# A change to a kernel

A Trainium2 kernel in raw Bass. Each change is traced through the code before it is run; then its result is given, and at the end why.

## The inputs

From the reference program:

~~~python
kernel_name = 'mk_cond_seq_d4_seqx_r4_a5e1bf'
~~~

The reference program's inputs, by name, type and shape:

~~~text
x: float32 [8, 512, 256]
cond_256: float32 [8, 64]
L0_cond_norm_w: float32 [256, 64]
L0_cond_up_w: float32 [2048, 256]
L0_cond_down_w: float32 [256, 1024]
L1_cond_Wd: float32 [128, 256]
L1_cond_bd: float32 [128]
L1_cond_Wu: float32 [256, 128]
L1_cond_bu: float32 [256]
L1_cond_Wdd: float32 [32768, 64]
L1_cond_bdd: float32 [32768]
L1_cond_Wdu: float32 [32768, 64]
L1_cond_bdu: float32 [32768]
L2_cond_attn_gamma_w: float32 [256, 64]
L2_cond_attn_beta_w: float32 [256, 64]
L2_cond_W_q: float32 [256, 256]
L2_cond_W_k: float32 [256, 256]
L2_cond_W_v: float32 [256, 256]
L2_cond_W_o: float32 [256, 256]
L2_cond_attn_alpha_w: float32 [256, 64]
L2_cond_ffn_gamma_w: float32 [256, 64]
L2_cond_ffn_beta_w: float32 [256, 64]
L2_cond_gate_w: float32 [1024, 256]
L2_cond_hidden_w: float32 [1024, 256]
L2_cond_out_w: float32 [256, 1024]
L2_cond_out_b: float32 [256]
L2_cond_ffn_alpha_w: float32 [256, 64]
L3_cond_weight: float32 [256]
L3_cond_bias: float32 [256]
L3_cond_lin_w: float32 [256, 64]
L3_cond_lin_b: float32 [256]
~~~

## The kernel

This version passes the check below. Parts that the changes do not touch are left out, as marked.

~~~python
from contextlib import ExitStack
import concourse.bass as bass
from concourse import mybir
F32 = mybir.dt.float32
F32R = mybir.dt.float32r
BF16 = mybir.dt.bfloat16
ACT = mybir.ActivationFunctionType
ALU = mybir.AluOpType
AX = mybir.AxisListType.X
P = 128
NB, L, D = 8, 512, 256
KD = D // P
C = 64
FF = 1024
KF = FF // P
BN = 128
# ... lines 17 to 19 left out
KT = L // P
NT = NB * KT
# ... lines 22 to 29 left out
MAGIC = 12582912.0
NCHUNK = NB
# ... lines 32 to 45 left out
def build(nc, x, xT, condT, cond_w, vec, up_wT, down_wT, gen_w, gen_base, gen_bias,
          wqT, wkT, wvT, woT, gate_wT, hid_wT, out_wT, outT):
    ctx = ExitStack()
    with ctx:
# ... lines 50 to 58 left out
        xres = sb(ctx, "xres", [P, NB, KD, L])
        gen = sb(ctx, "gen", [P, NB, 512])
        cv = sb(ctx, "cv", [P, 8, KD, NB])
# ... lines 62 to 65 left out
        mean_w = sb(ctx, "mean_w", [P, P])
# ... lines 67 to 85 left out
def all_stages(nc, ctx, sb, pb, sem, x, xT, condT, cond_w, vec, up_wT, down_wT,
# ... lines 87 to 89 left out
    with ctx:
        cond_diag = sb(ctx, "cond_diag", [P, 2, NB])
        ident = sb(ctx, "ident", [P, P])
        ident_b = sb(ctx, "ident_b", [P, P], BF16)
        ones = sb(ctx, "ones", [P, P])
        ssq = sb(ctx, "ssq", [P, NT])
        rms = sb(ctx, "rms", [P, NT])
        r0 = sb(ctx, "r0", [P, NT])
# ... lines 98 to 103 left out
        wrec = sb(ctx, "wrec", [P, 1])
# ... lines 105 to 111 left out
        first = -(-nc.sbuf_base // 32) * 32
        sb(ctx, "arena", [P, (EARLY + LATE + first - nc.sbuf_base) // 4])
        place = [first, first + EARLY + LATE]
        def at(name, shape, dtype=F32):
# ... lines 116 to 125 left out
        chunk = [at(f"chunk{i}", [P, 8, L]) for i in range(2)]
        up_raw = chunk[0][:].rearrange("p a b -> p (a b)").rearrange("p (k n) -> p k n", k=KD)
        down_raw = chunk[1][:].rearrange("p a b -> p (a b)")[:, 0:KF * D]
        gen_out = [at(f"gen_out{i}", [P, L]) for i in range(ROUNDS)]
        bias = at("bias", [P, 512])
        condw = at("condw", [C, 8, D])
# ... lines 132 to 155 left out
        xtok = shared[:].rearrange("p (b t d) -> p b t d", b=NB, t=KT)
        up_hi = at("up_hi", [P, KD, 2 * FF], F32R)
        up_lo = at("up_lo", [P, KD, 2 * FF], F32R)
# ... lines 159 to 166 left out
        dq = at("dq", [P, KF, D], BF16)
        x1 = at("x1", [P, D])
        sq = at("sq", [P, D])
# ... lines 170 to 195 left out
        fsq = at("fsq", [P, KD, L])
        silu = [shared[:, n * L:(n + 1) * L] for n in range(2)]
        p_f = shared[:, 2 * L:3 * L]
        xsum = shared[:, 3 * L:4 * L]
        rstd = shared[:, 4 * L:5 * L]
# ... lines 201 to 204 left out
        with ExitStack() as banks:
            gate_ps = pb(banks, "gate_ps", [P, FF])
            val_ps = pb(banks, "val_ps", [P, FF])
# ... lines 208 to 213 left out
        av_ps = pb(ctx, "av_ps", [P, L])
        misc = pb(ctx, "misc_ps", [P, L])
        fgate_ps = [mx_ps[n][:] for n in range(2)]
# ... lines 217 to 224 stand in the diff
            "wv av_zeroed minus vaug_ones raw_hi raw_lo setup "
            "x1_hi x1_lo g_hi g_lo l1d_ps dn_f dn_hi dn_lo l1u_ps x2 sqa addA suma_ps lna rn "
# ... lines 227 to 229 left out
            "sqf addF sumf_ps lnf rf").split()}
        ring = [sem(ctx, f"b_ring{g}_loaded") for g in range(NG)]
# ... lines 232 to 238 stand in the diff
            return slice(c, c + 512)
        def round_of(n):
# ... lines 241 to 280 left out
        def normalise_heads(engine, eng, f):
# ... lines 282 to 284 left out
            engine.tensor_tensor(opk[:], opk[:], hf[:], ALU.mult).then_inc(S["on"], 1)
        def low_heads(engine, eng, f):
            wait(eng, "on_hi", f + 1)
            engine.tensor_tensor(m_lo[:], opk[:], m_hi[:].bitcast(F32), ALU.subtract).then_inc(S["on_lo"], 1)
# ... lines 289 to 298 left out
        stat = (av_ps, misc)
# ... lines 300 to 302 left out
        def wait_ffn(eng, name, count):
            if not (isinstance(count, int) and count <= 0):
                eng.wait_ge(F[name], count)
        PIECES = [(0, 0), (0, 1), (1, 0), (1, 1), (2, 0), (2, 1)]
        def piece(n, half):
            raw = raw_w[n][:].rearrange("p (k n) -> p k n", k=KF if n == 2 else KD)
            if n == 2:
                rows = slice(half * KF // 2, (half + 1) * KF // 2)
                return raw[:, rows], out_hi[half][:], out_lo[:, rows]
            c = slice(half * FF // 2, (half + 1) * FF // 2)
            hi, lo = ((gate_hi, gate_lo), (hid_hi, hid_lo))[n]
            return raw[:, :, c], hi[:, :, c], lo[:, :, c]
# ... lines 315 to 338 stand in the diff
                if cc == 4:
                    sp.wait_ge(A["x1"], 2 * KT)
# ... lines 341 to 343 left out
            for half in range(2):
                sp.dma_start(gen[:, :, half * 256:(half + 1) * 256],
                             gen_dram[half].rearrange("b p n -> p b n")).then_inc(A["gen_loaded"], 16)
            def load_ring(b, g):
                if isinstance(b, int) and b == 0:
                    sp.wait_ge(A["val_done"], NT)
# ... lines 350 to 467 left out
            for b, par, makes, ends in batches(sp):
                if ends:
                    sp.wait_ge(F["fin"], KD * b)
                    sp.dma_start(outT[bass.ds(b - 1, 1)].rearrange("a (k p) t -> p (a k) t", p=P), x_all(b - 1)) \
                        .then_inc(F["stored"], 16)
            for hh, cs in halves:
                sp.wait_ge(F["fin"], KD * (NB + hh))
                sp.dma_start(outT[NB - 1].rearrange("(k p) t -> p k t", p=P)[:, :, cs], xres[:, NB - 1, :, cs]) \
                    .then_inc(F["stored"], 16)
# ... lines 477 to 493 stand in the diff
            def sub(out, a, b):
                return nc.gpsimd.tensor_tensor(out, a, b, ALU.subtract)
# ... lines 496 to 501 left out
            def step(j, has_a, has_p, has_b, has_f, i):
# ... lines 503 to 528 left out
                if i == 12 and has_a:
                    wait(pool, "sqa", a + 1)
                    nc.gpsimd.tensor_tensor(tmp[:], hf[:, 0], hf[:, 1], ALU.add).then_inc(S["addA"], 1)
                if i == 14 and has_f:
# ... lines 533 to 535 left out
                    nc.gpsimd.tensor_tensor(tmp[:], hf[:, 0], hf[:, 1], ALU.add).then_inc(S["addF"], 1)
# ... lines 537 to 539 left out
                if i == NH - 1 and has_a:
                    wait_apart(pool, "rn", a + 1, (S["mx_zeroed"], 2))
                    if has_f:
# ... lines 543 to 548 stand in the diff
                    w_hi[w][:].rearrange("p k n -> p (k n)").bitcast(F32)).then_inc(S["raw_lo"], 1)
            opening(step)(0, NH - 1)
            pool.wait_ge(A["down"], NT)
# ... lines 552 to 555 left out
            for i in range(NH):
# ... lines 557 to 568 stand in the diff
            def up_high(n):
                act.wait_ge(A[f"up{n}_loaded"], 16)
                nc.scalar.activation(up_hi[:, :, up_cols(n)], up_raw[:, :, up_cols(n)], ACT.Copy) \
                    .then_inc(A["up_hi"], 1)
            def squares(n0, n1):
                for n in range(n0, n1):
                    if n:
                        act.wait_ge(A["sq_chain"], n)
                    nc.scalar.activation(sq[:], xtok[:, n // KT, n % KT], ACT.Square,
                                         accum_out=ssq[:, n:n + 1]).then_inc(A["sq_chain"], 1)
            def roots(n0, n1):
                act.wait_ge(A["sq_chain"], n1)
# ... lines 581 to 600 stand in the diff
                        .then_inc(A["cvx"], 1)
# ... lines 602 to 606 left out
            def evac_x1T(n, b, t):
                act.wait_ge(A["x1T_ps"], n + 1)
                nc.scalar.activation(xres[:, bass.ds(b, 1), :, t * P:(t + 1) * P]
# ... lines 610 to 630 left out
            def evac_heads(b, g):
# ... lines 632 to 634 left out
                copy(oaug[g % 2][:], av_ps[:]).then_inc(S["oaug"], 1)
# ... lines 636 to 723 left out
            for i in range(NB // 2):
                first, last = i == 0, i == NB // 2 - 1
                for c in range(2):
                    for t in range(KT):
# ... lines 728 to 731 left out
                        if not first or u >= 2:
                            evac_qT(n - 2)
# ... lines 734 to 740 stand in the diff
                                             scale=r0[:, bass.ds(n, 1)]).then_inc(A["gelu"], 1)
                        if first and u == 0:
# ... lines 743 to 745 left out
                            nc.scalar.activation(xs_hi[1 - c][:], xs_f[:], ACT.Copy).then_inc(A["xs_hi"], 1)
# ... lines 747 to 757 stand in the diff
                            high_weights("o")
# ... lines 759 to 762 left out
            evac_qT(NT - 2)
            evac_x1T(NT - 3, NB - 1, 1)
            upto(0, 6)
            evac_qT(NT - 1)
            evac_x1T(NT - 2, NB - 1, 2)
# ... lines 768 to 773 left out
            for b, par, makes, ends in batches(act):
                for f in range(KF):
# ... lines 776 to 784 left out
                    if f == 4 and ends:
                        wait_ffn(act, "d", b)
                        nc.scalar.activation(fsq[:], d[:], ACT.Square).then_inc(F["sq"], 1)
# ... lines 788 to 791 left out
                    if f == 2 and makes:
                        for k in range(KD):
                            wait_ffn(act, "t", KD * b + k + 1)
                            nc.scalar.activation(x_of(b, k), x_of(b, k), ACT.Identity,
                                                 bias=afob[:, k, bass.ds(b, 1)]).then_inc(F["xb"], 1)
# ... lines 797 to 803 stand in the diff
                    if f == 7 and ends:
                        wait_ffn(act, "e", b)
                        for k in range(KD):
                            nc.scalar.activation(x_of(b - 1, k), d[:, k], ACT.Identity, scale=w2[:, k:k + 1],
                                                 bias=c3[:, k, bass.ds(b - 1, 1)]).then_inc(F["fin"], 1)
            for hh, cs in halves:
                wait_ffn(act, "d", NB + hh)
# ... lines 811 to 817 stand in the diff
            for hh, cs in halves:
                wait_ffn(act, "e", NB + hh)
                for k in range(KD):
                    nc.scalar.activation(xres[:, NB - 1, k, cs], d[:, k, cs], ACT.Identity, scale=w2[:, k:k + 1],
                                         bias=c3[:, k, NB - 1:NB]).then_inc(F["fin"], 1)
        @block.vector
        def _(dve):
            def scaled_x(b):
                if isinstance(b, int):
                    if b < 2:
                        dve.wait_ge(A[f"xT{b}_loaded"], 16)
                    else:
                        dve.wait_ge(A["xT_loaded"], 16 * (NB - 2))
# ... lines 831 to 833 left out
                for k in range(KD):
                    ins = nc.vector.tensor_scalar(
                        xs_f[:, k], xres[:, bass.ds(b, 1), k].rearrange("p a t -> p (a t)"),
                        cv[:, C_NORM, k, bass.ds(b, 1)], None, ALU.mult)
                ins.then_inc(A["xs_f"], 1)
            def low_x(b, par):
                dve.wait_ge(A["xs_hi"], b + 1)
                if not (isinstance(b, int) and b < 2):
                    dve.wait_ge(A["val_done"], 4 * (b - 1))
# ... lines 843 to 880 stand in the diff
                                               op0=ALU.mult, op1=ALU.add).then_inc(A["basev"], 1)
                dve.wait_ge(A["basev"], 1)
                dve.wait_ge(A["cvx"], KD)
                nc.vector.tensor_tensor(w2[:], vecs[:, V_W], vecs[:, V_W], ALU.mult)
                for k in range(KD):
                    nc.vector.tensor_scalar(c3[:, k], tb[:, k], vecs[:, V_B, k:k + 1], vecs[:, V_W, k:k + 1],
                                            ALU.add, ALU.mult).then_inc(A["c3"], 1)
                    nc.vector.tensor_scalar(afob[:, k], cv[:, C_AF, k], vecs[:, V_OB, k:k + 1], None, ALU.mult)
# ... lines 889 to 891 left out
            def residual(n, b, t):
# ... lines 893 to 895 left out
                nc.vector.scalar_tensor_tensor(
                    out=x1[:], in0=y_ps[:, 0:D], scalar=deq[:, t:t + 1],
                    in1=xtok[:, bass.ds(b, 1), t].rearrange("p a d -> p (a d)"),
                    op0=ALU.mult, op1=ALU.add).then_inc(A["x1"], 1)
            def generated(b):
                if b == 0:
                    dve.wait_ge(A["gen_loaded"], 32)
                nc.vector.scalar_tensor_tensor(out=gen[:, b], in0=gen[:, b], scalar=0.1, in1=base[:],
                                               op0=ALU.mult, op1=ALU.add).then_inc(A["gend"], 1)
# ... lines 905 to 909 left out
            def step(j, has_a, has_p, has_b, has_f, i):
                a, p, b, f = j + 1, j, j - 1, j - 2
                def take_maxima(tiles):
                    if has_max(i, has_p, has_b):
                        mb, h = head_of(j, i)
                        for qt in tiles:
                            wait(dve, "mx_ready", KT * (NH * mb + h) + qt + 1)
# ... lines 917 to 921 left out
                if 2 <= i < 6 and has_p:
                    m = i - 2
                    wait(dve, "qk_hi", 4 * p + m + 1)
                    nc.vector.tensor_tensor(stage[m % 2][:, 1], misc[:], stage[m % 2][:, 0].bitcast(F32),
                                            ALU.subtract).then_inc(S["qk_lo"], 1)
                if i in (10, 11) and has_a:
                    k = i - 10
                    wait(dve, "l1u_ps", KD * a + k + 1)
                    nc.vector.scalar_tensor_tensor(out=x_of(a, k), in0=misc[:],
                                                   scalar=vecs[:, V_BU, k:k + 1], in1=x_of(a, k),
                                                   op0=ALU.add, op1=ALU.add).then_inc(S["x2"], 1)
                if i in (12, 13) and has_f:
                    k = i - 12
                    wait(dve, "op_ps", KD * f + k + 1)
                    nc.vector.scalar_tensor_tensor(out=x_of(f, k), in0=misc[:],
                                                   scalar=cv[:, C_AA, k, bass.ds(f, 1)], in1=x_of(f, k),
                                                   op0=ALU.mult, op1=ALU.add).then_inc(S["x3"], 1)
# ... lines 939 to 944 left out
            for i in range(NB // 2):
                first, last = i == 0, i == NB // 2 - 1
                for c in range(2):
                    for t in range(KT):
                        u = 4 * c + t
                        n = 8 * i + u
                        if not first or u >= 2:
                            m = u - 2
                            residual(n - 2, (2 * i + m // KT) if m >= 0 else 2 * i - 1, m % KT)
                        if n in DVE_PLAN:
# ... lines 955 to 961 stand in the diff
                        dve.wait_ge(A["h"], n + 1)
# ... lines 963 to 967 left out
                        nc.vector.reciprocal(arc[:], amax[:]).then_inc(A["qchain"], 1)
                        nc.vector.tensor_scalar(deq[:, t:t + 1], amax[:], wdq[:], None, ALU.mult)
                        dve.wait_ge(A["qchain"], 5 * n + 3)
                        nc.vector.tensor_scalar(asc[:], arc[:], 127.0, None, ALU.mult).then_inc(A["qchain"], 1)
                        dve.wait_ge(A["qchain"], 5 * n + 4)
                        nc.vector.tensor_scalar(rnd[:], h[:], asc[:], MAGIC, ALU.mult, ALU.add) \
                            .then_inc(A["qchain"], 1)
                        dve.wait_ge(A["qchain"], 5 * n + 5)
                        if not first or u:
# ... lines 977 to 989 stand in the diff
                            low_x(2 * i + c + 1, 1 - c)
                        if 20 <= n < 20 + NB:
                            generated(n - 20)
            residual(NT - 2, NB - 1, 2)
            upto(0, 9)
            residual(NT - 1, NB - 1, 3)
            upto(0, NH - 1)
            dve.wait_ge(A["x1T"], NT)
            nc.vector.memset(av_ps[:], 0.0).then_inc(S["av_zeroed"], 1)
            def normalise(b, par, stage):
                if stage == 0:
                    wait(dve, "rf", b + 1)
                    for k in range(KD):
                        nc.vector.scalar_tensor_tensor(out=tn[:, k], in0=x_of(b, k),
                                                       scalar=cv[:, C_GF, k, bass.ds(b, 1)],
                                                       in1=gen[:, bass.ds(b, 1)].rearrange("p a n -> p (a n)"),
                                                       op0=ALU.mult, op1=ALU.mult).then_inc(F["t"], 1)
                if stage == 1:
                    for k in range(KD):
                        wait_ffn(dve, "t", KD * b + k + 1)
                        nc.vector.tensor_scalar(ffn_hi[par][:, k], tn[:, k], cv[:, C_BF, k, bass.ds(b, 1)], None,
                                                ALU.add).then_inc(F["h"], 1)
                if stage == 2:
                    for k in range(KD):
                        wait_ffn(dve, "h", 2 * KD * b + k + 1)
                        nc.vector.scalar_tensor_tensor(out=ffn_lo[par][:, k], in0=tn[:, k],
                                                       scalar=cv[:, C_BF, k, bass.ds(b, 1)],
                                                       in1=ffn_hi[par][:, k].bitcast(F32),
                                                       op0=ALU.add, op1=ALU.subtract).then_inc(F["h"], 1)
# ... lines 1019 to 1028 left out
            for turn in iterations(dve):
                for i in range(NH):
                    step(*turn, i)
                    if isinstance(turn[0], int) and turn[0] == NB:
                        for n in {11: (0, 1), 12: (2,), 13: (3,)}.get(i, ()):
                            split_weights(n)
                        if i == 14:
                            wait(dve, "st_ready", 2 * (NH * (NB - 1) + GH * 3))
                            wait(dve, "vaug", KT * NB)
# ... lines 1038 to 1042 left out
            for b, par, makes, ends in batches(dve):
                for f in range(KF):
# ... lines 1045 to 1057 left out
                    if f == 1 and ends:
                        wait_ffn(dve, "out_step", KF * b)
                        for k in range(KD):
                            wait_ffn(dve, "xb", KD * (b - 1) + k + 1)
                            nc.vector.scalar_tensor_tensor(out=x_of(b - 1, k), in0=fout_ps[k],
                                                           scalar=cv[:, C_AF, k, bass.ds(b - 1, 1)],
                                                           in1=x_of(b - 1, k), op0=ALU.mult, op1=ALU.add) \
                                .then_inc(F["x4"], 1)
# ... lines 1066 to 1078 stand in the diff
                    if f in (2, 4, 5) and not (isinstance(b, int) and b == NB - 1):
                        normalise(b + 1, 1 - par, (2, 4, 5).index(f))
            for hh, cs in halves:
                wait_ffn(dve, "out_step", KF * NB)
                for k in range(KD):
                    wait_ffn(dve, "xb", KD * (NB - 1) + k + 1)
                    nc.vector.scalar_tensor_tensor(out=xres[:, NB - 1, k, cs], in0=fout_ps[k][:, cs],
                                                   scalar=cv[:, C_AF, k, NB - 1:NB],
                                                   in1=xres[:, NB - 1, k, cs], op0=ALU.mult, op1=ALU.add) \
# ... lines 1088 to 1102 stand in the diff
        @block.tensor
        def _(pe):
            def cond_products(m0, m1):
                for m in range(m0, m1):
                    for k in range(KD):
                        o = (m * KD + k) * NB
                        ins = nc.tensor.matmul(gen_ps[:, o:o + NB], condw[:, m, k * P:(k + 1) * P],
# ... lines 1110 to 1122 stand in the diff
                nc.tensor.matmul(gen_ps[:, 256:257], ones[:], wabs[:], start=True, stop=True) \
                    .then_inc(A["wsum"], 1)
# ... lines 1125 to 1131 stand in the diff
                    for s, (k, a, w) in enumerate(steps):
                        ins = nc.tensor.matmul(ps[:, half * 512:(half + 1) * 512],
                                               a[:, k, t * P:(t + 1) * P], w[:, k, o:o + 512],
                                               start=s == 0, stop=s == len(steps) - 1)
                return ins
# ... lines 1137 to 1150 left out
            def transpose_x1(n):
# ... lines 1152 to 1154 left out
                for k in range(KD):
                    ins = nc.tensor.transpose(x1T_ps[:, k, 0:P], x1[:, k * P:(k + 1) * P], ident[:])
                ins.then_inc(A["x1T_ps"], 1)
            def generate(cc, r, c):
# ... lines 1159 to 1164 stand in the diff
                for ct in range(4):
                    ins = nc.tensor.matmul(gen_ps[32 * ct:32 * ct + 2 * NB, :],
                                           cond_diag[:].rearrange("p a b -> p (a b)"), chunk[c][:, 4 * r + ct],
# ... lines 1168 to 1189 left out
            def step(j, has_a, has_p, has_b, has_f, i):
# ... lines 1191 to 1286 left out
                if i == 13 and has_a:
                    take_misc("lna", a + 1)
                    wait(pe, "addA", a + 1)
                    nc.tensor.matmul(misc[:], mean_w[:], tmp[:], start=True, stop=True).then_inc(S["suma_ps"], 1)
                if i == 14 and has_f:
                    take_misc("lnf", f + 1)
                    wait(pe, "addF", f + 1)
                    nc.tensor.matmul(misc[:], mean_w[:], tmp[:], start=True, stop=True).then_inc(S["sumf_ps"], 1)
            upto = opening(step)
            free[:] = []
            for i in range(NB // 2):
                first = i == 0
                for c in range(2):
                    for t in range(KT):
# ... lines 1301 to 1303 left out
                            pe.wait_ge(A["xs"], 2 * i + c + 1)
                        if not first or u:
# ... lines 1306 to 1313 stand in the diff
                        if (n, "gate") in PE_PLAN:
# ... lines 1315 to 1323 stand in the diff
                            transpose_x1(n - 2)
                        if round_of(n):
# ... lines 1326 to 1329 left out
            down(NT - 2)
            upto(0, 6)
            transpose_q(NT - 1)
# ... lines 1333 to 1362 left out
            for b, par, makes, ends in batches(pe):
                rows = (lambda k: ffn_hi[par][:, k], lambda k: ffn_lo[par][:, k])
                for f in range(KF):
# ... lines 1366 to 1374 left out
                                                   lambda k: hid_lo[:, k, f * P:(f + 1) * P]),
                                rows, range(KD)).then_inc(F["hid_done"], 1)
# ... lines 1377 to 1387 stand in the diff
                        if isinstance(b, int) and b == 0 and g in (0, KF // 2):
                            wait_ffn(pe, "w_lo", 5 if g == 0 else 6)
                        if f == 2:
                            wait_ffn(pe, "x4", KD * b)
# ... lines 1392 to 1397 left out
            for g in (KF - 2, KF - 1):
                wait_ffn(pe, "p_lo", KF * (NB - 1) + g + 1)
                for k in range(KD):
                    ins = ffn_product(fout_ps[k], (lambda _: out_hi[1][:, g - KF // 2, k * P:(k + 1) * P],
                                                   lambda _: out_lo[:, g, k * P:(k + 1) * P]),
                                      (lambda _: p_hi[g % 4][:], lambda _: p_lo[g % 4][:]), range(1),
# ... lines 1404 to 1414 stand in the diff
    from concourse.bass_utils import run_bass_kernel_spmd
# ... lines 1416 to 1422 left out
    cond_w = np.stack([t(a[n]) for n in (
# ... lines 1424 to 1426 left out
    up = a["L1_cond_Wdu"].reshape(D, BN, C).transpose(2, 1, 0).reshape(C, BN * D)
    gen_w = np.concatenate([down, up]).reshape(P, NCHUNK, 8, L).transpose(1, 0, 2, 3)
# ... lines 1429 to 1448 left out
~~~

## The check

Each version is built for the chip and then run in the instruction-level simulator with its race detector on. The run must end, and the outputs must be finite and agree with the reference within bounds. A version can fail by a data race, a semaphore race, a deadlock, NaN or inf, wrong values, a read of memory that it has not written, or a refusal by the build. The simulator fills memory that was never written with NaN and refuses most reads of bytes that still belong to an earlier tile.

## Change 1, to the kernel above

~~~diff
--- before.py
+++ after.py
@@ -217,8 +217,8 @@
         fhid_ps = [st_ps[n][:, 0] for n in range(2)]
         fout_ps = [st_ps[n][:, 1] for n in range(2)]
         A = {n: sem(ctx, "a_" + n) for n in (
-            "up0_loaded up1_loaded up2_loaded up3_loaded down_loaded norm_loaded small_loaded cond_zeroed cond_loaded xT0_loaded xT1_loaded x0_loaded xT_loaded x_loaded "
-            "chunk0_loaded chunk1_loaded base_loaded consts ident up_hi up_lo down_abs wsum wq_chain down_q "
+            "up0_loaded up1_loaded up2_loaded up3_loaded xb1_loaded down_loaded norm_loaded small_loaded cond_zeroed cond_loaded xT0_loaded xT1_loaded x0_loaded xT_loaded x_loaded "
+            "chunk0_loaded chunk1_loaded base_loaded consts up_hi up_lo up_lo_p down_abs wsum wq_chain down_q "
             "cond_ps cv cvx c3 sq_chain ssq r0sq r0 xs_f xs_hi xs gate_done gelu val_done h qchain q "
             "qT_ps qT down x1 x1T_ps x1T gen_zeroed gen_ps gen gen0_stored gen1_stored gen_loaded gend basev").split()}
         S = {n: sem(ctx, "b_" + n) for n in (
@@ -232,7 +232,7 @@
         mrow = [sem(ctx, f"b_mrow{g}_loaded") for g in range(NG)]
         F = {n: sem(ctx, "c_" + n) for n in (
             "w_hi w_lo t h gate_done silu hid_done pf p_hi p_lo out_step "
-            "xb x4 xsum mean d sq sqsum var ln rstd e fin stored").split()}
+            "xb x4 added stat d sq ln rstd e fin stored").split()}
         block = ctx.enter_context(nc.Block())
         def up_cols(n):
             c = (n + 2) % 4 * 512
@@ -315,24 +315,36 @@
         ending = flags(NB + 1)
         @block.sync
         def _(sp):
-            sp.dma_start(xres[:, 0], xT[0].rearrange("(k p) t -> p k t", p=P)).then_inc(A["xT0_loaded"], 16)
-            for n in range(4):
+            def load_up(n):
                 c = up_cols(n)
                 sp.dma_start(up_raw[:, :, c], up_wT[:, c].rearrange("(k p) n -> p k n", p=P)) \
                     .then_inc(A[f"up{n}_loaded"], 16)
-            sp.dma_start(xtok[:, 0], x[0].rearrange("(t p) d -> p t d", p=P)).then_inc(A["x0_loaded"], 16)
+            def load_xT(b):
+                sp.dma_start(xres[:, b], xT[b].rearrange("(k p) t -> p k t", p=P)) \
+                    .then_inc(A[f"xT{b}_loaded" if b < 2 else "xT_loaded"], 16)
+            def load_x(b):
+                sp.dma_start(xtok[:, b], x[b].rearrange("(t p) d -> p t d", p=P)) \
+                    .then_inc(A[("x0_loaded", "xb1_loaded")[b] if b < 2 else "x_loaded"], 16)
+            load_up(0)
+            load_xT(0)
+            for n in range(1, 4):
+                load_up(n)
+            load_x(0)
             sp.dma_start(down_raw.rearrange("p (k n) -> p k n", k=KF),
                          down_wT.rearrange("(k p) n -> p k n", p=P)).then_inc(A["down_loaded"], 16)
-            for b in range(1, NB):
-                sp.dma_start(xres[:, b], xT[b].rearrange("(k p) t -> p k t", p=P)) \
-                    .then_inc(A["xT1_loaded" if b == 1 else "xT_loaded"], 16)
-                sp.dma_start(xtok[:, b], x[b].rearrange("(t p) d -> p t d", p=P)).then_inc(A["x_loaded"], 16)
+            load_xT(1)
+            load_x(1)
+            sp.wait_ge(A["up_lo"], 2)
+            sp.wait_ge(A["up_lo_p"], 2)
+            sp.dma_start(chunk[0][:], gen_w[0]).then_inc(A["chunk0_loaded"], 16)
             sp.dma_start(base[:], gen_base).then_inc(A["base_loaded"], 16)
             sp.dma_start(bias[:], gen_bias).then_inc(A["base_loaded"], 16)
-            sp.wait_ge(A["up_lo"], 4)
-            sp.dma_start(chunk[0][:], gen_w[0]).then_inc(A["chunk0_loaded"], 16)
+            for b in range(2, NB):
+                load_xT(b)
             sp.wait_ge(A["down_q"], 1)
             sp.dma_start(chunk[1][:], gen_w[1]).then_inc(A["chunk1_loaded"], 16)
+            for b in range(2, NB):
+                load_x(b)
             for cc in range(2, NCHUNK):
                 sp.wait_ge(A["gen_ps"], ROUNDS * (cc - 1))
                 sp.dma_start(chunk[cc % 2][:], gen_w[cc]).then_inc(A[f"chunk{cc % 2}_loaded"], 16)
@@ -477,17 +489,16 @@
             sp.wait_ge(F["stored"], 16 * (NB + 1))
         @block.gpsimd
         def _(pool):
-            nc.gpsimd.memset(cond_diag[:], 0.0).then_inc(A["cond_zeroed"], 1)
             nc.gpsimd.memset(ones[:], 1.0).then_inc(A["consts"], 1)
             nc.gpsimd.memset(mean_w[:], 1.0 / D).then_inc(A["consts"], 1)
             nc.gpsimd.memset(eps6[:], 1e-6).then_inc(A["consts"], 1)
             nc.gpsimd.memset(eps5[:], 1e-5).then_inc(A["consts"], 1)
-            nc.gpsimd.memset(ident[:], 0.0).then_inc(A["ident"], 1)
-            nc.gpsimd.memset(ident_b[:], 0.0).then_inc(A["ident"], 1)
-            pool.wait_ge(A["ident"], 2)
+            nc.gpsimd.memset(ident[:], 0.0).then_inc(A["consts"], 1)
+            nc.gpsimd.memset(ident_b[:], 0.0).then_inc(A["consts"], 1)
+            pool.wait_ge(A["consts"], 6)
             for m in (ident, ident_b):
                 nc.gpsimd.affine_select(out=m[:], in_=m[:], compare_op=ALU.not_equal, fill=1.0, base=0,
-                                        pattern=[[-1, P]], channel_multiplier=1).then_inc(A["ident"], 1)
+                                        pattern=[[-1, P]], channel_multiplier=1).then_inc(A["consts"], 1)
             nc.gpsimd.memset(dens[:], -1.0).then_inc(S["minus"], 1)
             for m in mx:
                 nc.gpsimd.memset(m[:], 0.0).then_inc(S["mx_zeroed"], 1)
@@ -543,6 +554,16 @@
                         wait_apart(pool, "addF", f + 1, (S["mx_zeroed"], 2))
                     for k in range(KD):
                         nc.gpsimd.tensor_tensor(hf[:, k], x_of(a, k), rn[:], ALU.mult).then_inc(S["t"], 1)
+            for n in (1, 3):
+                pool.wait_ge(A["up_hi"], n + 1)
+                nc.gpsimd.tensor_tensor(up_lo[:, :, up_cols(n)], up_raw[:, :, up_cols(n)],
+                                        up_hi[:, :, up_cols(n)].bitcast(F32), ALU.subtract).then_inc(A["up_lo_p"], 1)
+            pool.wait_ge(A["wq_chain"], 4)
+            nc.gpsimd.tensor_scalar(down_raw, down_raw, MAGIC, -1.0, ALU.subtract, ALU.max) \
+                .then_inc(A["wq_chain"], 1)
+            pool.wait_ge(A["wq_chain"], 5)
+            nc.gpsimd.tensor_scalar(dq[:].rearrange("p k n -> p (k n)"), down_raw, 1.0, None, ALU.min) \
+                .then_inc(A["down_q"], 1)
             for n, w in enumerate("qko"):
                 wait(pool, "raw_hi", n + 1)
                 sub(w_lo[w][:].rearrange("p k n -> p (k n)"), shared[:, n * 512:(n + 1) * 512],
@@ -557,12 +578,11 @@
                 step(*ending, i)
         @block.scalar
         def _(act):
+            act.dma_start(cond_diag[0:C, 0, :], condT).then_inc(A["cond_loaded"], 16)
             act.dma_start(condw[:, 0], cond_w[0]).then_inc(A["norm_loaded"], 16)
-            act.wait_ge(A["cond_zeroed"], 1)
-            act.dma_start(cond_diag[0:C, 0, :], condT).then_inc(A["cond_loaded"], 16)
-            act.dma_start(cond_diag[C:2 * C, 1, :], condT).then_inc(A["cond_loaded"], 16)
+            act.dma_start(condw[:, 1:8], cond_w[1:8].rearrange("m c d -> c m d")).then_inc(A["small_loaded"], 16)
+            act.dma_start(cond_diag[C:2 * C, 1, :], condT).then_inc(A["small_loaded"], 16)
             act.dma_start(vecs[:], vec).then_inc(A["small_loaded"], 16)
-            act.dma_start(condw[:, 1:8], cond_w[1:8].rearrange("m c d -> c m d")).then_inc(A["small_loaded"], 16)
             def copy_cond(m0, m1):
                 nc.scalar.activation(cv[:, m0:m1].rearrange("p m k b -> p (m k b)"),
                                      gen_ps[:, m0 * KD * NB:m1 * KD * NB], ACT.Copy).then_inc(A["cv"], 1)
@@ -581,20 +601,20 @@
                 act.wait_ge(A["consts"], 4)
                 nc.scalar.activation(rms[:, n0:n1], ssq[:, n0:n1], ACT.Sqrt,
                                      bias=eps6[:], scale=1.0 / D).then_inc(A["r0sq"], 1)
+            up_high(0)
             act.wait_ge(A["cond_ps"], 1)
             copy_cond(0, 1)
-            up_high(0)
+            up_high(1)
             act.wait_ge(A["xs_f"], 1)
             nc.scalar.activation(xs_hi[0][:], xs_f[:], ACT.Copy).then_inc(A["xs_hi"], 1)
-            up_high(1)
+            up_high(2)
+            up_high(3)
+            act.wait_ge(A["cond_ps"], 2)
+            copy_cond(1, 8)
             act.wait_ge(A["x0_loaded"], 16)
             squares(0, KT)
             roots(0, KT)
-            up_high(2)
-            up_high(3)
             def later_condition():
-                act.wait_ge(A["cond_ps"], 2)
-                copy_cond(1, 8)
                 act.wait_ge(A["cv"], 2)
                 for k in range(KD):
                     nc.scalar.activation(tb[:, k], cv[:, C_LIN, k], ACT.Tanh, bias=vecs[:, V_LB, k:k + 1]) \
@@ -734,7 +754,7 @@
                         if not first or u >= 3:
                             evac_x1T(n - 3, (2 * i + (u - 3) // KT) if u >= 3 else 2 * i - 1, (t - 3) % KT)
                         act.wait_ge(A["gate_done"], n + 1)
-                        act.wait_ge(A["r0"], 1 if first and u < 4 else 2)
+                        act.wait_ge(A["r0"], 1 + u // KT if first else 3)
                         if not first or u:
                             act.wait_ge(A["h"], n)
                         nc.scalar.activation(gelu[:], gate_ps[:], ACT.Gelu,
@@ -747,11 +767,15 @@
                         if round_of(n - 1):
                             store_round(*round_of(n - 1))
                         if first and u == 2:
-                            act.wait_ge(A["x_loaded"], 16 * (NB - 1))
-                            squares(KT, 4 * KT)
-                        if first and u == 3:
-                            squares(4 * KT, NT)
-                            roots(KT, NT)
+                            act.wait_ge(A["xb1_loaded"], 16)
+                            squares(KT, 2 * KT)
+                            roots(KT, 2 * KT)
+                        if first and u == 5:
+                            act.wait_ge(A["x_loaded"], 16 * (NB - 2))
+                            squares(2 * KT, 5 * KT)
+                        if first and u == 6:
+                            squares(5 * KT, NT)
+                            roots(2 * KT, NT)
                         if n == 18:
                             high_weights("qk")
                         if n == 19:
@@ -797,7 +821,7 @@
                     if f == 4 and ends:
                         if not (isinstance(b, int) and b == 1):
                             nc.scalar.preload_act_table_set("natural_log_exp_and_others")
-                        wait_ffn(act, "var", b)
+                        wait_ffn(act, "stat", 2 * b)
                         nc.scalar.activation(rstd, av_ps[:], ACT.Ln, bias=eps5[:]).then_inc(F["ln"], 1)
                         wait_ffn(act, "ln", b)
                         nc.scalar.activation(rstd, rstd, ACT.Exp, scale=-0.5).then_inc(F["rstd"], 1)
@@ -811,7 +835,7 @@
                 nc.scalar.activation(fsq[:, :, cs], d[:, :, cs], ACT.Square).then_inc(F["sq"], 1)
             nc.scalar.preload_act_table_set("natural_log_exp_and_others")
             for hh, cs in halves:
-                wait_ffn(act, "var", NB + hh)
+                wait_ffn(act, "stat", 2 * NB + 1 + hh)
                 nc.scalar.activation(rstd[:, cs], stat[hh][:, cs], ACT.Ln, bias=eps5[:]).then_inc(F["ln"], 1)
                 wait_ffn(act, "ln", NB + hh)
                 nc.scalar.activation(rstd[:, cs], rstd[:, cs], ACT.Exp, scale=-0.5).then_inc(F["rstd"], 1)
@@ -843,38 +867,32 @@
                 nc.vector.tensor_tensor(xs_lo[par][:], xs_f[:], xs_hi[par][:].bitcast(F32),
                                         ALU.subtract).then_inc(A["xs"], 1)
             nc.vector.memset(gen_ps[:], 0.0).then_inc(A["gen_zeroed"], 1)
+            nc.vector.memset(cond_diag[0:C, 1, :], 0.0).then_inc(A["cond_zeroed"], 1)
+            nc.vector.memset(cond_diag[C:2 * C, 0, :], 0.0).then_inc(A["cond_zeroed"], 1)
             dve.wait_ge(A["cv"], 1)
             nc.vector.tensor_scalar(cv[:, C_NORM], cv[:, C_NORM], 1.0, None, ALU.add).then_inc(A["c3"], 1)
             dve.wait_ge(A["c3"], 1)
             scaled_x(0)
-            for n in range(4):
+            for n in (0, 2):
                 dve.wait_ge(A["up_hi"], n + 1)
                 nc.vector.tensor_tensor(up_lo[:, :, up_cols(n)], up_raw[:, :, up_cols(n)],
                                         up_hi[:, :, up_cols(n)].bitcast(F32), ALU.subtract).then_inc(A["up_lo"], 1)
                 if n == 0:
                     low_x(0, 0)
-                if n == 1:
-                    dve.wait_ge(A["r0sq"], 1)
-                    nc.vector.reciprocal(r0[:, 0:KT], rms[:, 0:KT]).then_inc(A["r0"], 1)
             dve.wait_ge(A["down_loaded"], 16)
             nc.vector.tensor_reduce(wabs[:], down_raw, AX, ALU.add, apply_absolute_value=True) \
                 .then_inc(A["down_abs"], 1)
+            dve.wait_ge(A["r0sq"], 1)
+            nc.vector.reciprocal(r0[:, 0:KT], rms[:, 0:KT]).then_inc(A["r0"], 1)
             dve.wait_ge(A["wsum"], 1)
             nc.vector.tensor_scalar(wmean[:], gen_ps[:, 256:257], 1.0 / (D * FF), 1e-5, ALU.mult, ALU.max) \
                 .then_inc(A["wq_chain"], 1)
             dve.wait_ge(A["wq_chain"], 1)
             nc.vector.reciprocal(wrec[:], wmean[:]).then_inc(A["wq_chain"], 1)
             nc.vector.tensor_scalar(wdq[:], wmean[:], 1.0 / 127.0, None, ALU.mult).then_inc(A["wq_chain"], 1)
-            def quantise_down():
-                dve.wait_ge(A["wq_chain"], 3)
-                nc.vector.tensor_scalar(down_raw, down_raw, wrec[:], MAGIC, ALU.mult, ALU.add) \
-                    .then_inc(A["wq_chain"], 1)
-                dve.wait_ge(A["wq_chain"], 4)
-                nc.vector.tensor_scalar(down_raw, down_raw, MAGIC, -1.0, ALU.subtract, ALU.max) \
-                    .then_inc(A["wq_chain"], 1)
-                dve.wait_ge(A["wq_chain"], 5)
-                nc.vector.tensor_scalar(dq[:].rearrange("p k n -> p (k n)"), down_raw, 1.0, None, ALU.min) \
-                    .then_inc(A["down_q"], 1)
+            dve.wait_ge(A["wq_chain"], 3)
+            nc.vector.tensor_scalar(down_raw, down_raw, wrec[:], MAGIC, ALU.mult, ALU.add) \
+                .then_inc(A["wq_chain"], 1)
             def later_constants():
                 dve.wait_ge(A["base_loaded"], 32)
                 nc.vector.scalar_tensor_tensor(out=base[:], in0=bias[:], scalar=0.1, in1=base[:],
@@ -955,7 +973,7 @@
                             upto(*DVE_PLAN[n])
                         dve.wait_ge(A["val_done"], n + 1)
                         dve.wait_ge(A["gelu"], n + 1)
-                        dve.wait_ge(A["r0"], 1 if first and u < 4 else 2)
+                        dve.wait_ge(A["r0"], 1 + u // KT if first else 3)
                         nc.vector.scalar_tensor_tensor(out=h[:], in0=val_ps[:], scalar=r0[:, bass.ds(n, 1)],
                                                        in1=gelu[:], op0=ALU.mult, op1=ALU.mult) \
                             .then_inc(A["h"], 1)
@@ -977,13 +995,14 @@
                             dve.wait_ge(A["qT_ps"], n)
                         nc.vector.tensor_scalar(q[:], rnd[:], MAGIC, 127.0, ALU.subtract, ALU.min) \
                             .then_inc(A["q"], 1)
-                        if first and u == 0:
-                            quantise_down()
                         if first and u == 2:
                             later_constants()
                         if first and u == 3:
                             dve.wait_ge(A["r0sq"], 2)
-                            nc.vector.reciprocal(r0[:, KT:NT], rms[:, KT:NT]).then_inc(A["r0"], 1)
+                            nc.vector.reciprocal(r0[:, KT:2 * KT], rms[:, KT:2 * KT]).then_inc(A["r0"], 1)
+                        if first and u == 7:
+                            dve.wait_ge(A["r0sq"], 3)
+                            nc.vector.reciprocal(r0[:, 2 * KT:NT], rms[:, 2 * KT:NT]).then_inc(A["r0"], 1)
                         if t == 0 and not (last and c):
                             scaled_x(2 * i + c + 1)
                         if t == 1 and not (last and c):
@@ -1066,13 +1085,13 @@
                     if f == 2 and ends:
                         wait_ffn(dve, "x4", KD * b)
                         nc.vector.tensor_tensor(xsum, x_of(b - 1, 0), x_of(b - 1, 1), ALU.add) \
-                            .then_inc(F["xsum"], 1)
+                            .then_inc(F["added"], 1)
                     if f == 3 and ends:
-                        wait_ffn(dve, "mean", b)
+                        wait_ffn(dve, "stat", 2 * b - 1)
                         nc.vector.tensor_tensor(d[:], x_all(b - 1), both(av_ps[:]), ALU.subtract).then_inc(F["d"], 1)
                     if f == 4 and ends:
                         wait_ffn(dve, "sq", b)
-                        nc.vector.tensor_tensor(xsum, fsq[:, 0], fsq[:, 1], ALU.add).then_inc(F["sqsum"], 1)
+                        nc.vector.tensor_tensor(xsum, fsq[:, 0], fsq[:, 1], ALU.add).then_inc(F["added"], 1)
                     if f == 6 and ends:
                         wait_ffn(dve, "rstd", b)
                         nc.vector.tensor_tensor(d[:], d[:], both(rstd), ALU.mult).then_inc(F["e"], 1)
@@ -1088,15 +1107,15 @@
                         .then_inc(F["x4"], 1)
                 wait_ffn(dve, "x4", KD * (NB + hh))
                 nc.vector.tensor_tensor(xsum[:, cs], xres[:, NB - 1, 0, cs], xres[:, NB - 1, 1, cs], ALU.add) \
-                    .then_inc(F["xsum"], 1)
+                    .then_inc(F["added"], 1)
             wait_ffn(dve, "fin", KD * (NB - 1))
             for hh, cs in halves:
-                wait_ffn(dve, "mean", NB + hh)
+                wait_ffn(dve, "stat", 2 * NB - 1 + hh)
                 nc.vector.tensor_tensor(d[:, :, cs], xres[:, NB - 1, :, cs], both(stat[hh][:, cs]), ALU.subtract) \
                     .then_inc(F["d"], 1)
             for hh, cs in halves:
                 wait_ffn(dve, "sq", NB + hh)
-                nc.vector.tensor_tensor(xsum[:, cs], fsq[:, 0, cs], fsq[:, 1, cs], ALU.add).then_inc(F["sqsum"], 1)
+                nc.vector.tensor_tensor(xsum[:, cs], fsq[:, 0, cs], fsq[:, 1, cs], ALU.add).then_inc(F["added"], 1)
             for hh, cs in halves:
                 wait_ffn(dve, "rstd", NB + hh)
                 nc.vector.tensor_tensor(d[:, :, cs], d[:, :, cs], both(rstd[:, cs]), ALU.mult).then_inc(F["e"], 1)
@@ -1110,13 +1129,13 @@
                                                cond_diag[0:C, 0, :], start=True, stop=True)
                 ins.then_inc(A["cond_ps"], 1)
             pe.wait_ge(A["norm_loaded"], 16)
-            pe.wait_ge(A["cond_loaded"], 32)
+            pe.wait_ge(A["cond_loaded"], 16)
             pe.wait_ge(A["gen_zeroed"], 1)
             cond_products(0, 1)
-            def setup_products():
-                pe.wait_ge(A["cv"], 1)
-                pe.wait_ge(A["small_loaded"], 32)
-                cond_products(1, 8)
+            pe.wait_ge(A["small_loaded"], 48)
+            pe.wait_ge(A["cv"], 1)
+            cond_products(1, 8)
+            def weight_sum():
                 pe.wait_ge(A["cv"], 2)
                 pe.wait_ge(A["down_abs"], 1)
                 pe.wait_ge(A["consts"], 4)
@@ -1125,7 +1144,9 @@
             def up(ps, col, par, t, split=None):
                 for half in range(2):
                     if split is not None:
-                        pe.wait_ge(A["up_lo"], split + half)
+                        pe.wait_ge(A["up_lo_p" if half else "up_lo"], split)
+                        if (split, half) == (2, 1):
+                            weight_sum()
                     o = col + half * 512
                     steps = [(k, a, w) for k in range(KD)
                              for a, w in hi_lo_passes((xs_hi[par], xs_lo[par]), (up_hi, up_lo))]
@@ -1159,6 +1180,7 @@
                 if r == 0:
                     pe.wait_ge(A[f"chunk{c}_loaded"], 16 * (cc // 2 + 1))
                 if isinstance(cc, int) and cc == 0 and r == 0:
+                    pe.wait_ge(A["cond_zeroed"], 2)
                     pe.wait_ge(A["wq_chain"], 1)
                 else:
                     pe.wait_ge(A["gen"], ROUNDS * cc + r)
@@ -1306,8 +1328,8 @@
                             pe.wait_ge(A["gelu"], n)
                         up(gate_ps, FF, c, t, 1 if first and not u else None).then_inc(A["gate_done"], 1)
                         if first and u == 0:
-                            pe.wait_ge(A["ident"], 4)
-                        if first and u == 1:
+                            pe.wait_ge(A["consts"], 8)
+                        if first and u == 2:
                             pe.wait_ge(A["down_q"], 1)
                         if not first or u >= 2:
                             down(n - 2)
@@ -1315,9 +1337,7 @@
                             upto(*PE_PLAN[n, "gate"])
                         if not first or u:
                             pe.wait_ge(A["h"], n)
-                        up(val_ps, 0, c, t, 3 if first and not u else None).then_inc(A["val_done"], 1)
-                        if first and u == 0:
-                            setup_products()
+                        up(val_ps, 0, c, t, 2 if first and not u else None).then_inc(A["val_done"], 1)
                         if not first or u >= 1:
                             transpose_q(n - 1)
                         if not first or u >= 2:
@@ -1377,11 +1397,11 @@
                     if f == 3 and ends:
                         if isinstance(b, int) and b == 1:
                             wait(pe, "oaug", NG * NB)
-                        wait_ffn(pe, "xsum", b)
-                        nc.tensor.matmul(av_ps[:], mean_w[:], xsum, start=True, stop=True).then_inc(F["mean"], 1)
+                        wait_ffn(pe, "added", 2 * b - 1)
+                        nc.tensor.matmul(av_ps[:], mean_w[:], xsum, start=True, stop=True).then_inc(F["stat"], 1)
                     if f == 5 and ends:
-                        wait_ffn(pe, "sqsum", b)
-                        nc.tensor.matmul(av_ps[:], mean_w[:], xsum, start=True, stop=True).then_inc(F["var"], 1)
+                        wait_ffn(pe, "added", 2 * b)
+                        nc.tensor.matmul(av_ps[:], mean_w[:], xsum, start=True, stop=True).then_inc(F["stat"], 1)
                     if makes and f >= 2 or ends and f < 2:
                         g = (f - 2) % KF
                         wait_ffn(pe, "p_lo", n - 1)
@@ -1404,11 +1424,11 @@
                                       False, g == KF - 1)
                 ins.then_inc(F["out_step"], 1)
             for hh, cs in halves:
-                wait_ffn(pe, "xsum", NB + hh)
-                nc.tensor.matmul(stat[hh][:, cs], mean_w[:], xsum[:, cs], start=True, stop=True)                     .then_inc(F["mean"], 1)
+                wait_ffn(pe, "added", 2 * NB - 1 + hh)
+                nc.tensor.matmul(stat[hh][:, cs], mean_w[:], xsum[:, cs], start=True, stop=True)                     .then_inc(F["stat"], 1)
             for hh, cs in halves:
-                wait_ffn(pe, "sqsum", NB + hh)
-                nc.tensor.matmul(stat[hh][:, cs], mean_w[:], xsum[:, cs], start=True, stop=True)                     .then_inc(F["var"], 1)
+                wait_ffn(pe, "added", 2 * NB + 1 + hh)
+                nc.tensor.matmul(stat[hh][:, cs], mean_w[:], xsum[:, cs], start=True, stop=True)                     .then_inc(F["stat"], 1)
 def kernel(**inputs):
     import numpy as np
     from concourse import bacc
~~~

### Trace

1. Hunks in order.
- Semaphore lists: A gains `xb1_loaded` and `up_lo_p` and loses `ident`. F replaces `xsum`/`sqsum` by `added` and `mean`/`var` by `stat`.
- SP: loads are reordered. `xb1_loaded` takes x[1], `x_loaded` now counts 6 loads, and chunk0 waits for `up_lo` 2 and `up_lo_p` 2.
- Pool: `cond_diag` memset is gone, the ident work counts on `consts`, and Pool takes up_lo columns 1 and 3 and two down-quantise ops.
- ACT: DMA order and `small_loaded` total change, up_high/copy_cond/squares are reordered, roots go in three groups.
- DVE: two memsets of `cond_diag` corners, up_lo 0 and 2, three r0 reciprocals, `added` counts.
- PE: `cond_loaded` 16, `small_loaded` 48, cond_products(1,8) moved early, `weight_sum` inside `up`, `consts` 8, `down_q` wait at u==2, `stat` counts.

2. `cond_diag` [P,2,8]. DMAs write [0:64,0] and [64:128,1]; DVE memsets write [0:64,1] and [64:128,0]. The four corners are disjoint and cover all 128 partitions, so dropping the ACT wait on `cond_zeroed` exposes no overlap. cond_products reads only [0:C,0], after `cond_loaded` 16. The full read in `generate` comes after `cond_zeroed` 2 and, earlier on PE, `small_loaded` 48. Three DMAs increment `small_loaded` by 16 each, so 48 is their full sum.

3. gen_ps, one bank. Could PE, ACT and DVE meet in it? DVE memset leads to `gen_zeroed`, then cond_products(0,1) and `cond_ps` 1. ACT copies (`cv` 1), PE waits `cv` 1 and writes columns 16 to 127 (`cond_ps` 2), and ACT copies (`cv` 2). weight_sum waits `cv` 2 and writes column 256 (`wsum`), DVE reads it (`wq_chain` 1), and generate waits `wq_chain` 1. Each pair is ordered.

4. up_lo split. up_cols gives n=0: 1024, n=1: 1536, n=2: 0, n=3: 512. The gate call has col=FF=1024, split 1: half 0 waits `up_lo` 1 (n=0) and half 1 waits `up_lo_p` 1 (n=1). The val call has col 0, split 2: `up_lo` 2 is n=2 and `up_lo_p` 2 is n=3. Each product has its own columns covered. Pool waits `up_hi` 2 and 4, DVE 1 and 3, and ACT issues up_high 0,1,2,3 in order. Chunk0 reuses up_raw's bytes after both counters reach 2, which implies `up_hi` 4: no reader is left.

5. weight_sum at (split, half)==(2,1) sits before the second val half, in gen_ps's own bank, so it breaks no accumulation. It needs `down_abs`. Is there a cycle? DVE reaches down_abs after cv 1, scaled_x, up_lo 0, low_x(0,0) (xs_hi from ACT) and up_lo 2 (`up_hi` 3). ACT reaches up_high(3) without waiting for DVE except `xs_f`, then `cond_ps` 2, which PE supplies before its first `up`. DVE then waits `r0sq` 1, from ACT after `x0_loaded` and `consts` 4. None needs wsum. No cycle.

6. Quantise chain. DVE increments `wq_chain` 1, 2, 3, waits 3, and writes down_raw for 4. Pool waits 4, writes for 5, waits 5, then writes dq and raises `down_q`. The in-place Pool step has its wait. The two engines' increments are ordered by 4 before 5, so no wait has an ambiguous value. Operands are SBUF only, which suits GpSimd: the Trainium skill's PSUM page bars it only from PSUM. The values are fp32 with immediates and dq is bf16 as before. up_lo on Pool has the same form as `sub` into w_lo.

7. `down_q` at u==2 on PE precedes `down(0)`, the first dq read. At u==1 PE needs the bf16 identity for transpose_q(0); `consts` 8 at u==0 covers it. SP's chunk1 load waits `down_q` 1, so the Pool reads of down_raw are finished.

8. `consts`. Six memsets then two affine_selects, all Pool. Waits for 4 (PE, ACT) need the first four memsets; could later memsets fill the count first? The skill calls GPSIMD strict FIFO per core, with an instruction complete only when all eight cores are done, so the order of increments holds. Pool's wait 6 precedes affine_select.

9. r0. ACT and DVE wait 1+u//4: 1 for u 0..3, 2 for 4..7, 3 afterwards. DVE gives 1 before the loop, 2 at the end of u==3 (`r0sq` 2, ACT after u==2) and 3 at the end of u==7 (`r0sq` 3, ACT after u==6). ACT's own wait for r0 2 is at u==4, after it supplied r0sq 2. `sq_chain` targets are 4, 8, 32; squares (0,4), (4,8), (8,20), (20,32) cover all. Rows used at n=4 (4..7) and n=8 (8..31) exist by then.

10. x loads. `x_loaded` gets 6×16=96 and the wait is 16*(NB-2)=96. These loads follow SP's `down_q` wait; `down_q` depends only on step u=0 of PE, so ACT's u==5 wait is met. residual for b=1 starts at n=6 on DVE, after its r0sq 2, hence after xb1_loaded. b=2 starts at n=10, after r0sq 3. `xT_loaded` also gets 96, matching scaled_x; scaled_x(2) runs at n=4 and SP issues those loads before its `down_q` wait.

11. The `cc == 4` wait on `x1` 8 is unchanged and falls after all x loads on SP. The reuse of shared columns 0..2047 by raw weights lies within x[0] and x[1] (2048 columns), already squared and added by then.

12. FFN counters. For batch b (1..7): added 2b-1 then 2b, stat likewise. After the loop both are 14. Last batch: xsum adds 15, 16, PE waits 2NB-1+hh = 15, 16; stat 15, 16 and DVE waits the same. Square sums give 17, 18 and PE waits 2NB+1+hh = 17, 18; ACT waits stat 17, 18. Could `added` 2b come before PE read xsum? DVE waits `sq` b, which follows `d`, which follows stat 2b-1. That closes it. av_ps: the variance matmul waits added 2b, after d was read.

13. Names. Printed lines use no `A["ident"]`, `F["mean"]`, `F["var"]`, `F["xsum"]` or `F["sqsum"]` any more. Left-out lines cannot be judged. Semaphore total drops by one. No SBUF allocation changes.

14. Weighing: no step leads to a failure. The riskiest new access is Pool's in-place work on down_raw behind DVE, closed by `pool.wait_ge(A["wq_chain"], 4)` and 5; next is the unordered corner memset of cond_diag, closed by disjointness and `pe.wait_ge(A["cond_zeroed"], 2)`. The forecast is that the version passes.

Verdict before the run: it passes the check (chance of passing: 88 in 100).

### Result

The version passed the check. It also gave the right result on a Trainium2 chip.

## Why change 1 passed

A near version failed with a data race:

~~~text
RaceCondition: Serialization hazard (Pool instruction with Q7 core 0 writing SBUF partitions 64-79 then Pool instruction with Q7 core 4 writing SBUF partitions 64-79): the earlier instruction is Pool instruction #6 and engine Pool is only synchronized with Pool instructions through #4 when the current instruction issues; two Q7 cores both reading, or both writing, the same 16 SBUF partitions at the same time can corrupt data and hang the Pool engine (seen on trn2 hardware). Make the Pool engine wait for the earlier instruction's completion before it issues the current one.
Earlier instruction:
[cut]
~~~

From that version to this one:

~~~diff
--- before.py
+++ after.py
@@ -490,6 +490,4 @@
         @block.gpsimd
         def _(pool):
-            nc.gpsimd.memset(cond_diag[0:C, 1, :], 0.0).then_inc(A["cond_zeroed"], 1)
-            nc.gpsimd.memset(cond_diag[C:2 * C, 0, :], 0.0).then_inc(A["cond_zeroed"], 1)
             nc.gpsimd.memset(ones[:], 1.0).then_inc(A["consts"], 1)
             nc.gpsimd.memset(mean_w[:], 1.0 / D).then_inc(A["consts"], 1)
@@ -870,4 +868,6 @@
                                         ALU.subtract).then_inc(A["xs"], 1)
             nc.vector.memset(gen_ps[:], 0.0).then_inc(A["gen_zeroed"], 1)
+            nc.vector.memset(cond_diag[0:C, 1, :], 0.0).then_inc(A["cond_zeroed"], 1)
+            nc.vector.memset(cond_diag[C:2 * C, 0, :], 0.0).then_inc(A["cond_zeroed"], 1)
             dve.wait_ge(A["cv"], 1)
             nc.vector.tensor_scalar(cv[:, C_NORM], cv[:, C_NORM], 1.0, None, ALU.add).then_inc(A["c3"], 1)
~~~

The easiest break was clearing the corners of `cond_diag` that no DMA fills. This version does it on DVE: `nc.vector.memset(cond_diag[C:2 * C, 0, :], 0.0)`.

The near version put the same two memsets first on Pool. With `C = 64`, the second starts at partition 64, so Q7 core 0 writes partitions 64-79. The next instruction, `nc.gpsimd.memset(ones[:], 1.0)`, starts at 0, so core 4 writes 64-79. The buffers differ and no Pool wait stood between them. The message states the rule: two Q7 cores must not both write the same 16 SBUF partitions at once, so Pool has to wait for the earlier instruction. It names the cores and partitions. The text of #6 is cut, but only the two memsets left Pool between the versions, and only the second starts at partition 64, where core 0 writes 64-79. The GPSIMD page supports the mechanism: consecutive Pool instructions are no barrier between cores.

DVE has no Q7 cores. The printed Pool work that remains uses whole tiles or free-dimension slices: `ones[:]`, `ident[:]`, `up_lo[:, :, up_cols(n)]`, `down_raw`. The original avoided the hazard by clearing `cond_diag[:]` whole from partition 0.

The corner values stay right because they are disjoint from the DMA corners, and `pe.wait_ge(A["cond_zeroed"], 2)` precedes the first full read in `generate`.

The trace in hindsight. The forecast was right. Step 2 decided the values: four disjoint corners and a wait for `cond_zeroed` 2. It did not ask why the corner memsets belong on DVE. Step 8 came nearest, noting per-core order on Pool, but used it only for the `consts` count and never compared start partitions between neighbouring Pool instructions. That is the rule the near version broke.

The recounts hold: 3×16 = 48, 6×16 = 96, final `added` and `stat` waits 15 to 18, and one semaphore fewer.

Step 7's identity use, step 11's claim that the squares and adds are done, and step 12's batch range rest partly on left-out lines. The pass settles them for the check, and the chip run separately gave the right result.

To carry over. When a memset of part of the partitions is added or moved between engines, compare its start partition with its neighbours on Pool: two Pool instructions with different start partitions can put two Q7 cores on the same 16 partitions, even in different buffers, unless Pool waits between them.
